# A change to a kernel

A Trainium2 kernel in raw Bass. Each change is traced through the code before it is run; then its result is given, and at the end why.

## The inputs

The reference program's inputs, by name, type and shape:

~~~text
x: float32 [1, 256, 256]
ctx_768: float32 [1, 4096, 192]
L0_xattn_Wq: float32 [256, 1024]
L0_xattn_Wk: float32 [192, 1024]
L0_xattn_Wv: float32 [192, 1024]
L0_xattn_Wo: float32 [1024, 256]
L0_xattn_bo: float32 [256]
L0_attn_w_attn: float32 [256, 288]
L0_attn_w_proj: float32 [256, 256]
L0_ffn_router_w: float32 [256, 8]
L0_ffn_router_b: float32 [8]
L0_ffn_routed_w1: float32 [8, 256, 128]
L0_ffn_routed_w3: float32 [8, 256, 128]
L0_ffn_routed_w2: float32 [8, 128, 256]
L0_ffn_shared_w1: float32 [2, 256, 128]
L0_ffn_shared_w3: float32 [2, 256, 128]
L0_ffn_shared_w2: float32 [2, 128, 256]
~~~

## The kernel

This version passes the check below. Parts that the changes do not touch are left out, as marked.

~~~python
from contextlib import ExitStack
import concourse.bass as bass
import numpy as np
from concourse import mybir
F32 = mybir.dt.float32
F16 = mybir.dt.float16
BF16 = mybir.dt.bfloat16
U32 = mybir.dt.uint32
ALU = mybir.AluOpType
ACT = mybir.ActivationFunctionType
AX_X = mybir.AxisListType.X
P = 128
N = 256
NQ = N // P
D = 256
DC = D // P
M = 4096
CD = 192
HEADS = 16
HD = 64
PAIRS = HEADS // 2
TILES = M // P
CHUNK = 512
CHUNKS = M // CHUNK
GROUP = 4
GROUPS = TILES // GROUP
RESTACK = 1024
RESTACKS = M // RESTACK
PROBS = 8
W_SCALE = 256.0
MAX_UNIT = 64.0
Q_SCALE = float(HD) ** -0.5
EPS = 1e-5
SHD = 16
SH8 = P // SHD
S_SCALE = float(SHD) ** -0.5
MASKED = -1e30
FILLS_0, FILLS = 4, 12
E = 8
ES = 2
EA = E + ES
H = 128
TE = NQ * EA
HEAD = 8
Q_STEP = 8
K_STEP = 9
MAX_STEP = 11
V_STEPS = (17, 19, 21, 23, 25, 29)
V_STEPS_FIRST = (17, 18, 19, 20, 22, 24, 27, 30)
M4_STEP = 27
ROWS_STEP = 29
MAXES = 2 * NQ * CHUNKS
IDENT_CONSTS, ZERO_CONSTS, QK_CONSTS, ALL_CONSTS = 6, 8, 10, 19
MAX_UNITS = float(np.array([MAX_UNIT] * 2, np.float16).view(np.float32)[0])
DVE_HI = (3, 5)
HI_LAG, LO_LAG = 2, 4
O_COLS = 2 * HD + 1
V_COLS = O_COLS + 1
P_SCALE = 64.0
POOL_K, POOL_V = 3, 7
COPIES = 4
A1, B1, A2, B2 = range(4)
def build(nc, x, ctx_main, ctx_tail, w_kv, w_q, w_o, bo, w_sq, w_sk, w_sv, w_proj, router_w,
          router_b, w1, w3, w2, out):
    with ExitStack() as stack:
        def sb(name, shape, dt):
            return stack.enter_context(nc.sbuf_tensor(name, shape, dt))
        def sem(name):
            return stack.enter_context(nc.semaphore(name))
# ... lines 70 to 111 left out
        head_rows = sb("head_rows", [P, SH8], F32)
# ... lines 113 to 119 left out
        sy = sb("sy", [P, NQ, D], F32)
        k_st_f32 = k_st[:, :, :].rearrange("p a m -> p (a m)").bitcast(F32)
        sp = k_st_f32[:, 0:12 * 512].rearrange("p (f n) -> p f n", n=512)
        sk_blocks = k_st_f32[:, 12 * 512:16 * 512].rearrange("p (h n) -> p h n", h=SH8)
        v_flat = v[:, :, :, :].rearrange("p t a n -> p (t a n)")
        yt = sb("yt", [P, DC, N], F32)
# ... lines 126 to 145 left out
        bank = [stack.enter_context(nc.psum_tensor(f"bank{i}", [P, 512], F32)) for i in range(8)]
        score_b = bank[0:2]
        out_b = (bank[2], bank[7])
        kv_b = bank[3:5]
        max_b = bank[5:7]
        x_loaded, bo_loaded, w_tail_loaded = sem("x_loaded"), sem("bo_loaded"), sem("w_tail_loaded")
        w2_loaded = sem("w2_loaded")
# ... lines 153 to 165 left out
        q_stacked = sem("q_stacked")
        scores_ready, probs_ready = sem("scores_ready"), sem("probs_ready")
        hi_ready, lo_ready = sem("hi_ready"), sem("lo_ready")
        lo_odd_ready = sem("lo_odd_ready")
        hi_weighed, lo_weighed = sem("hi_weighed"), sem("lo_weighed")
        out_taken, o_chain = sem("out_taken"), sem("o_chain")
        o_transposed, o_norm_t_ready = sem("o_transposed"), sem("o_norm_t_ready")
        copied = sem("copied")
        o_norm_ready, wo_ready, x_added = sem("o_norm_ready"), sem("wo_ready"), sem("x_added")
        var_ready, std_ready, xn_ready = sem("var_ready"), sem("std_ready"), sem("xn_ready")
        xt_psum, xt_ready = sem("xt_psum"), sem("xt_ready")
        sproj_ready, sproj_taken, sq_taken = sem("sproj_ready"), sem("sproj_taken"), sem("sq_taken")
        s_scores, s_neg, s_exp = sem("s_scores"), sem("s_neg"), sem("s_exp")
        s_pt, s_pt_hi, s_pt_lo, s_pv = sem("s_pt"), sem("s_pt_hi"), sem("s_pt_lo"), sem("s_pv")
        sy_ready, yt_psum, yt_ready, sproj_out = sem("sy_ready"), sem("yt_psum"), sem("yt_ready"), sem("sproj_out")
        var_tile_ready, inv_std_ready, xt3_psum, xt3_ready = sem("var_tile_ready"), sem("inv_std_ready"), sem("xt3_psum"), sem("xt3_ready")
        router_ready, gap_ready, gap_exp = sem("router_ready"), sem("gap_ready"), sem("gap_exp")
        h_ready, silu_ready, gated_ready = sem("h_ready"), sem("silu_ready"), sem("gated_ready")
        expert_out, expert_added = sem("expert_out"), sem("expert_added")
        dve_step = sem("dve_step")
        stored = sem("stored")
        block = stack.enter_context(nc.Block())
        def v_part(g, at):
            return v[:, GROUP * g:GROUP * (g + 1), :, at:at + HD].rearrange("p t a n -> p (t a) n")
        def kv_group(g):
            return kv_b[g % 2][:, :].rearrange("p (t n) -> p t n", n=HD)
        def raw_chunk(j):
            if j < 2:
                flat = probs[:, :, :].rearrange("p b n -> p (b n)")
            else:
                flat = v_f32
            at = (j % 2) * 2 * RESTACK
            return flat[:, at:at + RESTACK], flat[:, at + RESTACK:at + 2 * RESTACK]
        def wait_ctx_split(engine, j):
            engine.wait_ge(ctx_hi_ready, 2 * (j + 1))
            engine.wait_ge(ctx_lo_ready, min(j + 2, 4))
            if j > 0:
                engine.wait_ge(ctx_pool_lo, (1, 2, 4)[j - 1])
        def max_banks(former):
            return (*max_b,) if former else (*max_b, *score_b)
        def copy_buffer(m):
            return probs[:, PROBS - COPIES + m % COPIES, :]
        def wait_copy_used(engine, m):
            if m < CHUNKS - POOL_K:
                engine.wait_ge(k_lo_ready, POOL_K + m + 1)
            else:
                engine.wait_ge(v_lo_ready, POOL_K + m - CHUNKS + 1)
        def wait_lo(engine, p, t, last):
            if not last or t < HEAD:
                engine.wait_ge(lo_ready, p * TILES + t + 1)
            elif t % 2 == 0:
                engine.wait_ge(lo_ready, p * TILES + HEAD + (t - HEAD) // 2 + 1)
            else:
                engine.wait_ge(lo_odd_ready, (t - HEAD) // 2 + 1)
        def tokens(first, count):
            return slice(first, first + count)
        last_wo_b = (kv_b[0], out_b[0])
        def fill(f):
            if f < FILLS_0:
                return f // 2, 0, 4 * (f % 2), 4, P
            f -= FILLS_0
            return f // 4, 1, 2 * (f % 4), 2, 2 * P
        def gated(e):
            return ctx_hi[:, :].bitcast(F32)[:, (e % 16) * P:(e % 16 + 1) * P]
        def spt_of(f):
            if f < 8:
                both = v_flat[:, f * 1024:(f + 1) * 1024]
            else:
                both = (k_hi, k_lo)[(f - 8) // 2][:, ((f - 8) % 2) * 1024:((f - 8) % 2 + 1) * 1024]
            return both[:, 0:512], both[:, 512:1024]
        def repeated(ap, n):
            return ap.rearrange("p (a m) -> p a m", a=1).broadcast_to([ap.shape[0], n, ap.shape[1]])
        @block.sync
        def _(sp_q):
            sp_q.dma_start(x_in[:, :, :], x.rearrange("(h p) d -> p h d", p=P)).then_inc(x_loaded, 16)
            sp_q.dma_start(kv_raw[:, :], w_kv[0]).then_inc(kv_loaded, 16)
            def load_ctx(j):
                sl = tokens(RESTACK * j, RESTACK)
                main, tail = raw_chunk(j)
                sp_q.dma_start(main, ctx_main[:, sl]).then_inc(ctx_loaded[j], 16)
                sp_q.dma_start(tail[0:HD, :], ctx_tail[:, sl]).then_inc(ctx_loaded[j], 16)
                sp_q.dma_start(tail[HD:P, :], ctx_tail[:, sl]).then_inc(ctx_loaded[j], 16)
            load_ctx(0)
            sp_q.dma_start(q_raw[:, :, :], w_q[0]).then_inc(q_loaded, 16)
            load_ctx(1)
            sp_q.dma_start(bo_all[:, :], bo.rearrange("(a d) -> a d", a=1).broadcast_to([P, D])).then_inc(bo_loaded, 16)
            load_ctx(2)
            load_ctx(3)
# ... lines 254 to 257 left out
            def restack(g, parts, former_scores=None):
                sp_q.wait_ge(k_lo_ready, parts)
                sp_q.wait_ge(k_hi_ready, parts)
                if former_scores is not None:
                    sp_q.wait_ge(scores_ready, former_scores)
                sl = tokens(RESTACK * g, RESTACK)
                for rows, to, which, part in (
                    (slice(0, HD), slice(0, HD), A1, k_hi), (slice(0, HD), slice(0, HD), A2, k_hi),
                    (slice(HD, P), slice(HD, P), B1, k_hi), (slice(HD, P), slice(HD, P), B2, k_hi),
                    (slice(0, HD), slice(HD, P), A1, k_lo), (slice(HD, P), slice(0, HD), B1, k_lo),
                ):
                    sp_q.dma_start(k_st[to, which, sl], part[rows, sl]).then_inc(restacked[g], 16)
# ... lines 270 to 285 left out
                def now(value):
                    return sp_q.snap(sp_q.to_reg(value))
# ... lines 288 to 313 left out
            def const(ins):
                made[0] += 1
                ins.then_inc(consts, 1)
                pool.wait_ge(consts, made[0])
# ... lines 318 to 366 left out
            def step(p, t, first=False):
                pool.wait_ge(hi_ready, p * TILES + t + 1)
                if not first:
                    pool.wait_ge(lo_weighed, p * TILES + t + 1 - PROBS)
                pool.tensor_tensor(probs_lo[:, t % PROBS, :], probs[:, t % PROBS, :], probs_hi[:, t % PROBS, :],
                                   ALU.subtract).then_inc(lo_ready, 1)
# ... lines 373 to 381 left out
            def inverse_std(h, count):
                pool.wait_ge(var_tile_ready, count)
                pool.tensor_tensor(inv_std[:, h:h + 1], mean_var[:, h, 1:2], minus_half[:, :],
                                   ALU.pow).then_inc(inv_std_ready, 1)
# ... lines 386 to 392 left out
        def _(act):
# ... lines 394 to 397 left out
            def split_ctx(j):
                act.wait_ge(ctx_loaded[j], 48)
                sl = tokens(RESTACK * j, RESTACK)
                main, tail = raw_chunk(j)
                act.copy(ctx_hi[:, sl], main).then_inc(ctx_hi_ready, 1)
                act.copy(ctx_st[:, sl], tail).then_inc(ctx_hi_ready, 1)
            def step(p, t, first=False, last=False):
                act.wait_ge(scores_ready, p * TILES + t + 1)
                if not first:
                    wait_lo(act, p, t - PROBS, last)
                act.activation(probs[:, t % PROBS, :], score_b[t % 2][:, :], ACT.Exp).then_inc(probs_ready, 1)
                if last or (not first and t in DVE_HI):
                    return
                if not first:
                    act.wait_ge(hi_weighed, p * TILES + t + 1 - PROBS)
                    if t - 1 in DVE_HI:
                        act.wait_ge(hi_ready, p * TILES + t)
                act.activation(probs_hi[:, t % PROBS, :], score_b[t % 2][:, :], ACT.Exp).then_inc(hi_ready, 1)
            def copy(m, psum):
                if m == 0:
                    wait_ctx_split(act, 1)
                if m >= COPIES:
                    wait_copy_used(act, m - COPIES)
                act.activation(copy_buffer(m), psum[:, :], ACT.Copy, scale=1.0 / W_SCALE).then_inc(copied, 1)
            def prepare(n, t, former=True):
                if K_STEP <= t < K_STEP + CHUNKS:
                    c = t - K_STEP
                    act.wait_ge(kv_ready, n * (CHUNKS + GROUPS) + c + 1)
                    if former:
                        act.wait_ge(restacked[c // 2], n * 96)
# ... lines 428 to 433 left out
                if t in steps:
                    values(n, steps.index(t), former)
            def values(n, g, former=True):
                act.wait_ge(kv_ready, n * (CHUNKS + GROUPS) + CHUNKS + g + 1)
                if former:
                    act.wait_ge(lo_weighed, (n - 1) * TILES + GROUP * (g + 1))
                elif g == 0:
                    wait_ctx_split(act, RESTACKS - 1)
                act.activation(v_part(g, HD), kv_group(g), ACT.Copy, scale=1.0 / W_SCALE).then_inc(v_hi_ready, 1)
                if not former and g < POOL_V:
                    copy(CHUNKS - POOL_K + g, kv_b[g % 2])
# ... lines 445 to 454 left out
            with act.Fori(0, PAIRS - 1) as i:
                for t in range(HEAD, TILES):
                    step(i, t)
                    prepare(i + 1, t)
                values(i + 1, GROUPS - 2)
                for t in range(HEAD):
                    step(i + 1, t)
                    if t == 3:
                        values(i + 1, GROUPS - 1)
            for t in range(HEAD, TILES):
                step(PAIRS - 1, t, last=True)
            def take_queries(c, psum, made):
                act.wait_ge(sproj_ready, made)
                act.activation(sq[:, c, :], psum[:, 0:N], ACT.Copy, scale=S_SCALE).then_inc(sq_taken, 1)
            take_queries(0, kv_b[1], 2)
            for f in range(FILLS + 2):
                if f >= 2:
                    act.wait_ge(s_pt, f - 1)
                    act.copy(spt_of(f - 2)[0], bank[3 + f % 2][:, :]).then_inc(s_pt_hi, 1)
                if f < FILLS:
                    _, _, _, heads, keys = fill(f)
                    act.wait_ge(s_neg, f + 1)
                    for h in range(heads):
                        last = act.activation(sp[:, f, h * keys:(h + 1) * keys],
                                              bank[f % 3][:, h * keys:(h + 1) * keys], ACT.Exp,
                                              bias=sneg[:, f, h:h + 1])
                    last.then_inc(s_exp, 1)
                if f == 1:
                    take_queries(1, bank[5], 3)
            for s in range(TE):
                act.wait_ge(h_ready, s + 1)
                if s >= 2:
                    act.wait_ge(gated_ready, s - 1)
                act.activation(act_h[:, s % 2, :], bank[s % 3][:, 0:P], ACT.Silu).then_inc(silu_ready, 1)
        @block.vector
        def _(dve):
            chain = [0]
            def link(ins):
                chain[0] += 1
                ins.then_inc(dve_step, 1)
                dve.wait_ge(dve_step, chain[0])
            def split_weights(n, former=True):
                dve.wait_ge(kv_loaded, n * 16 + 16)
                if former:
                    dve.wait_ge(kv_ready, n * (CHUNKS + GROUPS))
                dve.tensor_scalar(kv_hi[:, :], kv_raw[:, :], W_SCALE, None, ALU.mult).then_inc(w_split, 1)
                dve.wait_ge(w_split, n * 2 + 1)
                dve.scalar_tensor_tensor(kv_lo[:, :], kv_raw[:, :], W_SCALE, kv_hi[:, :],
                                         ALU.mult, ALU.subtract).then_inc(w_split, 1)
            dve.wait_ge(x_loaded, 16)
            for h in range(NQ):
# ... lines 506 to 510 left out
            for h in range(NQ):
                dve.tensor_scalar(xn[:, h, :], x_in[:, h, :], mean_var[:, h, 0:1], inv_std[:, h:h + 1],
                                  ALU.subtract, ALU.mult).then_inc(xn_ready, 1)
            split_weights(0, False)
            dve.wait_ge(xt_psum, 1)
            dve.tensor_copy(xt[:, :, :].rearrange("p c n -> p (c n)"), out_b[0][:, :]).then_inc(xt_ready, 1)
            def split_ctx(j):
                sl = tokens(RESTACK * j, RESTACK)
                dve.wait_ge(ctx_loaded[j], 48)
                dve.wait_ge(ctx_hi_ready, 2 * j + 1)
                main, tail = raw_chunk(j)
                dve.tensor_tensor(ctx_lo[:, sl], main, ctx_hi[:, sl], ALU.subtract).then_inc(ctx_lo_ready, 1)
                if j == 0:
                    dve.wait_ge(ctx_hi_ready, 2)
                    dve.tensor_tensor(ctx_st[HD:P, sl], tail[HD:P, :], ctx_st[HD:P, sl],
                                      ALU.subtract).then_inc(ctx_lo_ready, 1)
            def split_queries(n, former=True):
                dve.wait_ge(q_ready, n + 1)
                if former:
                    dve.wait_ge(max_ready, n * MAXES)
                    dve.wait_ge(q_stacked, n * 6)
                dve.tensor_scalar(q_nat[:, 0, :], kv_b[1][:, 0:N], Q_SCALE, None, ALU.mult).then_inc(q_taken, 1)
                dve.wait_ge(q_taken, n * 2 + 1)
                dve.scalar_tensor_tensor(q_nat[:, 1, :], kv_b[1][:, 0:N], Q_SCALE, q_nat[:, 0, :],
                                         ALU.mult, ALU.subtract).then_inc(q_taken, 1)
            def prepare(n, t, former=True):
                if t == Q_STEP:
                    split_weights(n, former)
                    split_queries(n, former)
                def part_max(j):
                    dve.wait_ge(max_ready, n * MAXES + j + 1)
                    if former and j == 0:
                        dve.wait_ge(max4_ready, n)
                    dve.tensor_reduce(max_part[:, j % 4, j // 4:j // 4 + 1], max_banks(former)[j % len(max_banks(former))][:, :], AX_X,
                                      ALU.max).then_inc(max_taken, 1)
# ... lines 546 to 550 left out
                if K_STEP <= t < K_STEP + (CHUNKS if former else POOL_K):
# ... lines 552 to 556 left out
                    dve.scalar_tensor_tensor(k_lo[:, sl], kv_b[c % 2][:, :], 1.0 / W_SCALE, k_hi[:, sl],
                                             ALU.mult, ALU.subtract).then_inc(k_lo_ready, 1)
                if former and t - 1 in V_STEPS:
                    values(n, V_STEPS.index(t - 1))
                if maxes and former:
                    part_max(2 * (t - MAX_STEP) + 1)
                if t == M4_STEP:
# ... lines 564 to 569 left out
                    dve.tensor_scalar(neg_max[:, :], max4[:, :], -1.0 / MAX_UNIT, float(np.log(P_SCALE)) / MAX_UNIT,
                                      ALU.mult, ALU.add).then_inc(neg_max_ready, 1)
            def values(n, g):
                dve.wait_ge(v_hi_ready, n * GROUPS + g + 1)
                dve.scalar_tensor_tensor(v_part(g, 0), kv_group(g), 1.0 / W_SCALE, v_part(g, HD),
                                         ALU.mult, ALU.subtract).then_inc(v_lo_ready, 1)
            def stack_queries(n, former=True):
                if former:
                    dve.wait_ge(scores_ready, n * TILES)
                dve.wait_ge(q_taken, n * 2 + 2)
                dve.tensor_copy(q_st[0:HD, A1:B2 + 1:2, :], q_nat[0:HD, :, :]).then_inc(q_stacked, 1)
                dve.tensor_copy(q_st[HD:P, B1:B2 + 1:2, :], q_nat[HD:P, :, :]).then_inc(q_stacked, 1)
                dve.tensor_copy(q_st[HD:P, A1, :], q_nat[0:HD, 0, :]).then_inc(q_stacked, 1)
                dve.tensor_copy(q_st[0:HD, B1, :], q_nat[HD:P, 0, :]).then_inc(q_stacked, 1)
                dve.wait_ge(rows_ready, n + 1)
                dve.tensor_copy(q_st[HD:HD + 1, A2, :], max_b[0][HD:HD + 1, 0:N]).then_inc(q_stacked, 1)
                dve.tensor_copy(q_st[0:1, B2, :], max_b[0][0:1, 0:N]).then_inc(q_stacked, 1)
            def take_output(p):
                dve.wait_ge(lo_weighed, p * TILES + TILES)
                dve.wait_ge(x_added, p + 1)
                for a in range(2):
                    dve.tensor_copy(o_parts[:, a, :, :].rearrange("p h n -> p (h n)"),
                                    out_b[a][:, 0:NQ * O_COLS]).then_inc(out_taken, 1)
            def normalise(p):
                dve.wait_ge(out_taken, 2 * p)
                dve.reciprocal(inv_sum[:, :, :, :], o_parts[:, :, :, 2 * HD:2 * HD + 1]).then_inc(o_chain, 1)
                dve.tensor_tensor(o_both[:, :, :, :], o_parts[:, :, :, HD:2 * HD], o_parts[:, :, :, 0:HD],
                                  ALU.add).then_inc(o_chain, 1)
                dve.wait_ge(o_chain, 2 * p)
                dve.wait_ge(x_added, p)
                for a in range(2):
                    ins = dve.tensor_tensor(o_norm[:, :, a, :], o_both[:, a, :, :],
                                            inv_sum[:, a, :, :].broadcast_to([P, NQ, HD]), ALU.mult)
                ins.then_inc(o_norm_ready, 1)
            def take_transposed(p):
                dve.wait_ge(o_transposed, p)
                dve.tensor_copy(o_norm_t[:, :], kv_b[0][:, 0:N]).then_inc(o_norm_t_ready, 1)
            def add_output(p):
                dve.wait_ge(wo_ready, p)
                dve.wait_ge(x_added, p)
                dve.tensor_tensor(xs[:, :, :].rearrange("p h d -> p (h d)"), kv_b[1][:, :],
                                  xs[:, :, :].rearrange("p h d -> p (h d)"), ALU.add).then_inc(x_added, 1)
# ... lines 612 to 662 left out
            def add_and_measure(h, psum):
                link(dve.tensor_tensor(xs[:, h, :], psum[:, 0:D], xs[:, h, :], ALU.add))
                link(dve.bn_stats(stats[:, h, :], xs[:, h, :]))
                link(dve.bn_aggr(mean_var[:, h, :], stats[:, h, :]))
                dve.tensor_scalar(mean_var[:, h, 1:2], mean_var[:, h, 1:2], EPS, None,
                                  ALU.add).then_inc(var_tile_ready, 1)
            def normalise_tile(h, count):
                dve.wait_ge(inv_std_ready, count)
                dve.tensor_scalar(xn[:, h, :], xs[:, h, :], mean_var[:, h, 0:1], inv_std[:, h:h + 1],
                                  ALU.subtract, ALU.mult).then_inc(xn_ready, 1)
            def take_tile(to, h, psum, psum_ready, count, taken):
                dve.wait_ge(psum_ready, count)
                dve.tensor_copy(to[:, :, h * P:(h + 1) * P],
                                psum[:, 0:DC * P].rearrange("p (c n) -> p c n", c=DC)).then_inc(taken, 1)
            dve.wait_ge(x_added, PAIRS)
            for h in range(NQ):
                dve.wait_ge(wo_ready, PAIRS + h)
                add_and_measure(h, last_wo_b[h])
            for h in range(NQ):
                normalise_tile(h, h + 1)
            for h in range(NQ):
                take_tile(xt, h, bank[h], xt_psum, 2 + h, xt_ready)
            dve.wait_ge(sproj_ready, 1)
            dve.wait_ge(consts, ALL_CONSTS)
            dve.tensor_tensor(sk_blocks[:, :, :], repeated(max_b[0][:, 0:N], SH8),
                              head_rows[:, :].rearrange("p (h a) -> p h a", a=1).broadcast_to([P, SH8, N]),
                              ALU.mult).then_inc(sproj_taken, 1)
            dve.memset(sv_hi[:, :, SHD:SHD + 1], 1.0)
            dve.memset(sv_lo[:, :, SHD:SHD + 1], 0.0).then_inc(sproj_taken, 1)
            def take_values():
                dve.wait_ge(sproj_ready, 4)
                sv_psum = max_b[1][:, 0:NQ * SHD].rearrange("p (h n) -> p h n", h=NQ)
                link(dve.tensor_copy(sv_hi[:, :, 0:SHD], sv_psum))
                dve.tensor_tensor(sv_lo[:, :, 0:SHD], sv_psum, sv_hi[:, :, 0:SHD], ALU.subtract).then_inc(sproj_taken, 1)
            def negative_maxima(f):
                heads = fill(f)[3]
                dve.wait_ge(s_scores, f + 1)
                link(dve.tensor_reduce(smax[:, f, 0:heads], bank[f % 3][:, :].rearrange("p (h k) -> p h k", h=heads),
                                       AX_X, ALU.max))
                dve.tensor_scalar(sneg[:, f, 0:heads], smax[:, f, 0:heads], -1.0, float(np.log(P_SCALE)),
                                  ALU.mult, ALU.add).then_inc(s_neg, 1)
            def take_transposes(f):
                hi, lo = spt_of(f)
                dve.wait_ge(s_pt_hi, f + 1)
                dve.tensor_tensor(lo, bank[3 + f % 2][:, :], hi, ALU.subtract).then_inc(s_pt_lo, 1)
            def head_outputs(h):
                dve.wait_ge(s_pv, (FILLS_0, FILLS)[h])
                o = bank[6 + h][:, 0:HEADS * (SHD + 1)].rearrange("p (g n) -> p g n", n=SHD + 1)
                link(dve.reciprocal(sinv[:, h, :], o[:, :, SHD]))
                dve.tensor_tensor(sy[:, h, :].rearrange("p (g n) -> p g n", n=SHD), o[:, :, 0:SHD],
                                  sinv[:, h, :].rearrange("p (g a) -> p g a", a=1).broadcast_to([P, HEADS, SHD]),
                                  ALU.mult).then_inc(sy_ready, 1)
            def top_two(h):
                dve.wait_ge(router_ready, h + 1)
                link(dve.tensor_tensor(logits[:, h, :], bank[6][:, 0:E], router_b_sb[:, :], ALU.add))
                link(dve.max(top8[:, h, :], logits[:, h, :]))
                link(dve.max_index(top_at[:, h, :], top8[:, h, :], logits[:, h, :]))
                dve.tensor_copy(top_no[:, h, :], top_at[:, h, 0:2])
                dve.tensor_tensor(gap[:, h:h + 1], top8[:, h, 1:2], top8[:, h, 0:1], ALU.subtract).then_inc(gap_ready, 1)
            def gate_values(h):
                dve.wait_ge(gap_exp, h + 1)
                link(dve.tensor_scalar(e_gap1[:, h:h + 1], e_gap[:, h:h + 1], 1.0, None, ALU.add))
                link(dve.reciprocal(gate12[:, h, 0:1], e_gap1[:, h:h + 1]))
                link(dve.tensor_tensor(gate12[:, h, 1:2], gate12[:, h, 0:1], e_gap[:, h:h + 1], ALU.mult))
            def spread_gates(h):
                for k, to in enumerate((first_gate, second_gate)):
                    ins = dve.tensor_scalar(to[:, h, :], expert_no[:, :], top_no[:, h, k:k + 1], gate12[:, h, k:k + 1],
                                            ALU.is_equal, ALU.mult)
                link(ins)
                link(dve.tensor_tensor(gates[:, h, :], first_gate[:, h, :], second_gate[:, h, :], ALU.add))
            for f in range(FILLS + 2):
# ... lines 734 to 738 left out
                    take_transposes(f - 2)
                if f == FILLS_0 + 3:
                    head_outputs(0)
                if f == FILLS_0 + 4:
                    take_tile(yt, 0, bank[5], yt_psum, 1, yt_ready)
                if f == FILLS_0 + 5:
                    dve.wait_ge(sproj_out, 1)
                    add_and_measure(0, bank[5])
                if f == FILLS_0 + 6:
                    normalise_tile(0, NQ + 1)
                if f == FILLS_0 + 7:
                    take_tile(xt, 0, bank[5], xt3_psum, 1, xt3_ready)
            head_outputs(1)
            def gate_up(s):
                dve.wait_ge(silu_ready, s + 1)
                dve.tensor_tensor(gated(s), bank[s % 3][:, P:2 * P], act_h[:, s % 2, :], ALU.mult).then_inc(gated_ready, 1)
            def add_expert(s):
                h, e = s // EA, s % EA
                dve.wait_ge(expert_out, s + 1)
                o = bank[3 + s % 2][:, 0:D]
                if e < E:
                    ins = dve.scalar_tensor_tensor(xs[:, h, :], o, gates[:, h, e:e + 1], xs[:, h, :], ALU.mult, ALU.add)
                else:
                    ins = dve.tensor_tensor(xs[:, h, :], o, xs[:, h, :], ALU.add)
                ins.then_inc(expert_added, 1)
                dve.wait_ge(expert_added, s + 1)
            gate_up(0)
            top_two(0)
            gate_up(1)
            take_tile(yt, 1, bank[5], yt_psum, 2, yt_ready)
            gate_values(0)
            gate_up(2)
            spread_gates(0)
            for s in range(TE):
                add_expert(s)
                if s + 3 < TE:
                    gate_up(s + 3)
                if s == 0:
                    dve.wait_ge(sproj_out, 2)
                    add_and_measure(1, bank[5])
                if s == 1:
                    normalise_tile(1, NQ + 2)
                if s == 2:
                    take_tile(xt, 1, bank[5], xt3_psum, 2, xt3_ready)
                if s == 4:
                    top_two(1)
                if s == 5:
                    gate_values(1)
                if s == 6:
                    spread_gates(1)
        @block.tensor
        def _(pe):
            def transposes(to, src, ready, count, done):
                pe.wait_ge(ready, count)
                for c in range(DC):
                    for h in range(NQ):
                        ins = pe.transpose(to[:, c * N + h * P:c * N + (h + 1) * P], src[:, h, c * P:(c + 1) * P], ident[:, :])
                ins.then_inc(done, 1)
            def keep_warm(products, psum):
                for _ in range(products):
                    pe.matmul(psum[:, 0:P], ident_h[:, :], ident_h[:, :], start=True, stop=True)
# ... lines 800 to 803 left out
            def wait_values(groups, pairs=0):
                pe.wait_ge(v_hi_ready, pairs * GROUPS + groups)
                pe.wait_ge(v_lo_ready, pairs * GROUPS + groups)
            def queries(n, former=True):
                pe.wait_ge(q_loaded, n * 16 + 16)
                if former:
                    pe.wait_ge(x_added, n)
                    wait_values(0, n)
                else:
                    pe.wait_ge(xt_ready, 1)
                for c in range(DC):
                    ins = pe.matmul(kv_b[1][:, 0:N], q_raw[:, c, :], xt[:, c, :], start=(c == 0), stop=(c == DC - 1))
                ins.then_inc(q_ready, 1)
            def five(main, tail):
                return ((kv_hi, main, ctx_hi), (kv_hi, main, ctx_lo), (kv_lo, main, ctx_hi),
                        (kv_hi, tail, ctx_st), (kv_lo, tail, ctx_st))
            def keys(n, c, former=True):
# ... lines 821 to 833 left out
                ins.then_inc(kv_ready, 1)
            def values(n, g, former=True):
                if not former:
                    pe.wait_ge(copied, CHUNKS - POOL_K + g - 1)
                elif g < 2:
                    pe.wait_ge(k_lo_ready, n * CHUNKS + CHUNKS - 1 + g)
                else:
                    wait_values(g - 1, n)
                for j in range(GROUP):
                    for s, (w, at, data) in enumerate(five(2 * P, 3 * P)):
                        ins = pe.matmul(kv_b[g % 2][:, j * P:(j + 1) * P], data[:, tokens(P * (GROUP * g + j), P)],
                                        w[:, at:at + P], start=(s == 0), stop=(s == 4))
                ins.then_inc(kv_ready, 1)
            def max_scores(n, j, former=True):
                h, a, c = j % 2, (j // 2) % 2, j // 4
                if a == 0 and h == 0:
                    pe.wait_ge(k_hi_ready, n * CHUNKS + c + 1)
                if j == 0:
                    pe.wait_ge(q_taken, n * 2 + 1)
                banks = len(max_banks(former))
                if j >= banks or former:
                    pe.wait_ge(max_taken, n * MAXES + j - banks + 1)
                r = slice(HD * a, HD * a + HD)
                pe.matmul(max_banks(former)[j % banks][:, :], q_nat[r, 0, h * P:(h + 1) * P], k_hi[r, tokens(CHUNK * c, CHUNK)],
                          start=True, stop=True).then_inc(max_ready, 1)
            def max_rows(n):
                pe.wait_ge(neg_max_ready, n + 1)
                pe.wait_ge(q_taken, n * 2 + 2)
                for a, row in ((0, HD), (1, 0)):
                    for h in range(NQ):
                        ins = pe.matmul(max_b[0][row:row + 1, h * P:(h + 1) * P], neg_max[:, a * 2 + h:a * 2 + h + 1],
                                        ident_h[:, :], start=True, stop=True)
                ins.then_inc(rows_ready, 1)
# ... lines 867 to 886 left out
            def scores(p, t, first=False, last=False):
                if not first or t >= 2:
                    pe.wait_ge(probs_ready if last and t - 2 >= HEAD else hi_ready, p * TILES + t - 1)
                if t % 8 == 0:
                    pe.wait_ge(restacked[t // 8], p * 96 + 96)
                if t == 0:
                    pe.wait_ge(q_stacked, p * 6 + 6)
                sl = tokens(P * t, P)
                for k, (one, two) in enumerate(((A1, A2), (B1, B2))):
                    o = score_b[t % 2][:, k * N:(k + 1) * N]
                    pe.matmul(o, k_st[:, one, sl], q_st[:, one, :], start=True, stop=False)
                    ins = pe.matmul(o, k_st[:, two, sl], q_st[:, two, :], start=False, stop=True)
                ins.then_inc(scores_ready, 1)
            def weigh_hi(p, t, first=False):
                pe.wait_ge(hi_ready, p * TILES + t + 1)
                if t % GROUP == 0:
                    wait_values(t // GROUP + 1, p)
                for a in range(2):
                    if t == 0 and not first:
                        pe.wait_ge(out_taken, 2 * p - 1 + a)
                    for h in range(NQ):
                        at = a * N + h * P
                        ins = pe.matmul(out_b[a][:, h * O_COLS:(h + 1) * O_COLS], probs_hi[:, t % PROBS, at:at + P],
                                        v[:, t, a, 0:O_COLS], start=(t == 0 and h == 0), stop=False)
                ins.then_inc(hi_weighed, 1)
            def weigh_lo(p, t, last=False):
                wait_lo(pe, p, t, last)
                for a in range(2):
                    for h in range(NQ):
                        at = a * N + h * P
                        ins = pe.matmul(out_b[a][:, h * O_COLS + HD:(h + 1) * O_COLS],
                                        probs_lo[:, t % PROBS, at:at + P], v[:, t, a, HD:O_COLS],
                                        start=False, stop=(t == TILES - 1 and h == NQ - 1))
                ins.then_inc(lo_weighed, 1)
            def transpose_output(p, last_values):
                pe.wait_ge(o_norm_ready, p)
                wait_values(-1, last_values)
                for h in range(NQ):
                    ins = pe.transpose(kv_b[0][:, h * P:(h + 1) * P], o_norm[:, h, :, :].rearrange("p a n -> p (a n)"),
                                       ident[:, :])
                ins.then_inc(o_transposed, 1)
            def project_output(p, last_values):
                pe.wait_ge(o_norm_t_ready, p)
                wait_values(0, last_values)
                pe.wait_ge(o_loaded, p * 16)
                for h in range(NQ):
                    ins = pe.matmul(kv_b[1][:, h * D:(h + 1) * D], o_norm_t[:, h * P:(h + 1) * P], o_raw[:, :],
                                    start=True, stop=True)
                ins.then_inc(wo_ready, 1)
# ... lines 936 to 947 left out
            def weigh(p, t, last=False):
                weigh_hi(p, t - HI_LAG)
                weigh_lo(p, t - LO_LAG, last)
            with pe.Fori(0, PAIRS - 1) as i:
                for t in range(HEAD, TILES):
                    scores(i, t)
                    prepare(i + 1, t, lambda: weigh(i, t))
                values(i + 1, GROUPS - 2)
                weigh_hi(i, TILES - 2)
                weigh_lo(i, TILES - 4)
                weigh_lo(i, TILES - 3)
                for t in range(HEAD):
                    scores(i + 1, t)
                    if t == 0:
                        values(i + 1, GROUPS - 1)
                        weigh_hi(i, TILES - 1)
                        weigh_lo(i, TILES - 2)
                    if t == 1:
                        weigh_lo(i, TILES - 1)
                    if t == 4:
                        transpose_output(i + 1, i + 2)
                    if t == 6:
                        project_output(i + 1, i + 2)
                    if t >= HI_LAG:
                        weigh_hi(i + 1, t - HI_LAG)
                    if t >= LO_LAG:
                        weigh_lo(i + 1, t - LO_LAG)
            for t in range(HEAD, TILES):
                scores(PAIRS - 1, t, last=True)
                weigh(PAIRS - 1, t, True)
            weigh_hi(PAIRS - 1, TILES - 2)
            weigh_hi(PAIRS - 1, TILES - 1)
            for t in range(TILES - LO_LAG, TILES):
                weigh_lo(PAIRS - 1, t, True)
            keep_warm(34, max_b[1])
            transpose_output(PAIRS, PAIRS)
            keep_warm(12, max_b[1])
            pe.wait_ge(o_norm_t_ready, PAIRS)
            pe.wait_ge(o_loaded, PAIRS * 16)
            for h in range(NQ):
                pe.matmul(last_wo_b[h][:, 0:D], o_norm_t[:, h * P:(h + 1) * P], o_raw[:, :],
                          start=True, stop=True).then_inc(wo_ready, 1)
            def tile_transposes(psum, src, h, ready, count, done):
                pe.wait_ge(ready, count)
                for c in range(DC):
                    ins = pe.transpose(psum[:, c * P:(c + 1) * P], src[:, h, c * P:(c + 1) * P], ident[:, :])
                ins.then_inc(done, 1)
            keep_warm(36, max_b[1])
            for h in range(NQ):
                tile_transposes(bank[h], xn, h, xn_ready, 3 + h, xt_psum)
            keep_warm(10, max_b[1])
            pe.wait_ge(xt_ready, 3)
            pe.wait_ge(w_tail_loaded, 16 * 8)
            pe.wait_ge(consts, ALL_CONSTS)
            for c in range(DC):
                ins = pe.matmul(max_b[0][:, 0:N], w_sk_sb[:, c, :], xt[:, c, :], start=(c == 0), stop=(c == DC - 1))
            ins.then_inc(sproj_ready, 1)
            def self_queries(f, psum):
                for c in range(DC):
                    ins = pe.matmul(psum[:, 0:N], w_sq_sb[:, c, f * P:(f + 1) * P], xt[:, c, :],
                                    start=(c == 0), stop=(c == DC - 1))
                ins.then_inc(sproj_ready, 1)
            def self_values():
                for h in range(NQ):
                    for c in range(DC):
                        ins = pe.matmul(max_b[1][:, h * SHD:(h + 1) * SHD], xt[:, c, h * P:(h + 1) * P],
                                        w_sv_sb[:, c, :], start=(c == 0), stop=(c == DC - 1))
                ins.then_inc(sproj_ready, 1)
            self_queries(0, kv_b[1])
            def self_scores(f):
                c, tile, h0, heads, nk = fill(f)
                pe.wait_ge(sproj_taken, 1)
                pe.wait_ge(sq_taken, c + 1)
                if f >= 3:
                    pe.wait_ge(s_exp, f - 2)
                pe.matmul(bank[f % 3][:, :], sq[:, c, tile * P:(tile + 1) * P], sk_blocks[:, h0:h0 + heads, 0:nk],
                          start=True, stop=False)
                diagonal = bank[f % 3][:, :].rearrange("p (h k) -> p h k", h=heads)[:, :, nk - P:nk]
                pe.matmul(diagonal, ident_b[:, :], diag4[:, 0:heads, :], start=False, stop=True).then_inc(s_scores, 1)
            def self_transposes(f):
                pe.wait_ge(s_exp, f + 1)
                if f >= 2:
                    pe.wait_ge(s_pt_lo, f - 1)
                for b in range(4):
                    ins = pe.transpose(bank[3 + f % 2][:, b * P:(b + 1) * P], sp[:, f, b * P:(b + 1) * P], ident[:, :])
                ins.then_inc(s_pt, 1)
            def self_weigh(f):
                c, tile, h0, heads, nk = fill(f)
                hi, lo = spt_of(f)
                pe.wait_ge(s_pt_lo, f + 1)
                pe.wait_ge(sproj_taken, 3)
                for h in range(heads):
                    at = (SH8 * c + h0 + h) * (SHD + 1)
                    o = bank[6 + tile][:, at:at + SHD + 1]
                    products = [(part, k, values_part) for k in range(nk // P)
                                for part, values_part in ((hi, sv_hi), (hi, sv_lo), (lo, sv_hi))]
                    for m, (part, k, values_part) in enumerate(products):
                        b = h * (nk // P) + k
                        ins = pe.matmul(o, part[:, b * P:(b + 1) * P], values_part[:, k, :],
                                        start=(m == 0), stop=(m == len(products) - 1))
                ins.then_inc(s_pv, 1)
            def self_project(h):
                pe.wait_ge(yt_ready, h + 1)
                for c in range(DC):
                    ins = pe.matmul(bank[5][:, 0:D], yt[:, c, h * P:(h + 1) * P], w_proj_sb[:, c, :],
                                    start=(c == 0), stop=(c == DC - 1))
                ins.then_inc(sproj_out, 1)
            def route(h):
                pe.wait_ge(xt3_ready, h + 1)
                if h == 1:
                    pe.wait_ge(gap_ready, 1)
                for c in range(DC):
                    ins = pe.matmul(bank[6][:, 0:E], xt[:, c, h * P:(h + 1) * P], router_w_sb[:, c, :],
                                    start=(c == 0), stop=(c == DC - 1))
                ins.then_inc(router_ready, 1)
            def expert_up(s):
                h, e = s // EA, s % EA
                if s < 3:
                    pe.wait_ge(s_exp, FILLS - 2 + s)
                else:
                    pe.wait_ge(gated_ready, s - 2)
                if e == 0:
                    pe.wait_ge(xt3_ready, h + 1)
                for k, w in enumerate((w1_sb, w3_sb)):
                    for c in range(DC):
                        ins = pe.matmul(bank[s % 3][:, k * P:(k + 1) * P], w[:, e, c, :], xt[:, c, h * P:(h + 1) * P],
                                        start=(c == 0), stop=(c == DC - 1))
                ins.then_inc(h_ready, 1)
            def expert_down(s):
                pe.wait_ge(gated_ready, s + 1)
                if s >= 2:
                    pe.wait_ge(expert_added, s - 1)
                pe.matmul(bank[3 + s % 2][:, 0:D], gated(s), w2_sb[:, s % EA, :],
                          start=True, stop=True).then_inc(expert_out, 1)
            for f in range(FILLS + 3):
                if f < FILLS:
                    self_scores(f)
                if f == 1:
                    self_queries(1, bank[5])
                    self_values()
                if 1 <= f <= FILLS:
                    self_transposes(f - 1)
                if f >= 3:
                    self_weigh(f - 3)
                if f == FILLS_0 + 4:
                    tile_transposes(bank[5], sy, 0, sy_ready, 1, yt_psum)
                if f == FILLS_0 + 5:
                    self_project(0)
                if f == FILLS_0 + 7:
                    tile_transposes(bank[5], xn, 0, xn_ready, 5, xt3_psum)
                if f == FILLS:
                    pe.wait_ge(w2_loaded, 16)
                    route(0)
                if f >= FILLS:
                    expert_up(f - FILLS)
            tile_transposes(bank[5], sy, 1, sy_ready, 2, yt_psum)
            for s in range(TE):
                expert_down(s)
                if s + 3 < TE:
                    expert_up(s + 3)
                if s == 0:
                    self_project(1)
                if s == 2:
                    tile_transposes(bank[5], xn, 1, xn_ready, 6, xt3_psum)
                if s == 4:
                    route(1)
def kernel(**inputs):
    import concourse.bacc as _bacc
    from concourse import mybir as _mybir
    from concourse.bass_utils import run_bass_kernel_spmd as _run
    a = {k: np.asarray(v) for k, v in inputs.items()}
    def by_pair(w):
        w = w.reshape(w.shape[0], PAIRS, P).transpose(1, 0, 2)
        return np.concatenate([w, w[-1:]], axis=0)
    wk, wv = by_pair(a["L0_xattn_Wk"]), by_pair(a["L0_xattn_Wv"])
    w_attn = a["L0_attn_w_attn"]
    arrays = {
        "x": a["x"][0],
        "ctx_main": a["ctx_768"][0].T[0:P],
        "ctx_tail": a["ctx_768"][0].T[P:CD],
        "w_kv": np.concatenate([part for w in (wk, wv) for part in (w[:, 0:P], np.concatenate([w[:, P:CD]] * 2, axis=1))], axis=2),
        "w_q": by_pair(a["L0_xattn_Wq"]).reshape(PAIRS + 1, DC, P, P).transpose(0, 2, 1, 3),
        "w_o": a["L0_xattn_Wo"].reshape(PAIRS, P, D),
        "bo": a["L0_xattn_bo"],
        "w_sq": w_attn[:, 0:D],
        "w_sk": np.concatenate([w_attn[:, D:D + SHD]] * SH8, axis=1),
        "w_sv": w_attn[:, D + SHD:D + 2 * SHD],
        "w_proj": a["L0_attn_w_proj"],
        "router_w": a["L0_ffn_router_w"],
        "router_b": a["L0_ffn_router_b"],
        "w1": np.concatenate([a["L0_ffn_routed_w1"], a["L0_ffn_shared_w1"]], axis=0),
        "w3": np.concatenate([a["L0_ffn_routed_w3"], a["L0_ffn_shared_w3"]], axis=0),
        "w2": np.concatenate([a["L0_ffn_routed_w2"], a["L0_ffn_shared_w2"]], axis=0),
    }
    arrays = {f"in_{k}": np.ascontiguousarray(v) for k, v in arrays.items()}
    nc = _bacc.Bacc("TRN2", target_bir_lowering=False, num_devices=1)
    args = [nc.dram_tensor(k, v.shape, _mybir.dt.from_np(v.dtype), kind="ExternalInput").ap() for k, v in arrays.items()]
    out = nc.dram_tensor("out", (N, D), F32, kind="ExternalOutput").ap()
    build(nc, *args, out)
    r = _run(nc, [arrays], core_ids=[0])
    return r.results[0]["out"].reshape(1, N, D)
~~~

## The check

Each version is built for the chip and then run in the instruction-level simulator with its race detector on. The run must end, and the outputs must be finite and agree with the reference within bounds. A version can fail by a data race, a semaphore race, a deadlock, NaN or inf, wrong values, a read of memory that it has not written, or a refusal by the build. The simulator fills memory that was never written with NaN and refuses most reads of bytes that still belong to an earlier tile.

## Change 1, to the kernel above

~~~diff
--- before.py
+++ after.py
@@ -175,6 +175,7 @@
         var_ready, std_ready, xn_ready = sem("var_ready"), sem("std_ready"), sem("xn_ready")
         xt_psum, xt_ready = sem("xt_psum"), sem("xt_ready")
         sproj_ready, sproj_taken, sq_taken = sem("sproj_ready"), sem("sproj_taken"), sem("sq_taken")
+        sk_ready = sem("sk_ready")
         s_scores, s_neg, s_exp = sem("s_scores"), sem("s_neg"), sem("s_exp")
         s_pt, s_pt_hi, s_pt_lo, s_pv = sem("s_pt"), sem("s_pt_hi"), sem("s_pt_lo"), sem("s_pv")
         sy_ready, yt_psum, yt_ready, sproj_out = sem("sy_ready"), sem("yt_psum"), sem("yt_ready"), sem("sproj_out")
@@ -684,9 +685,10 @@
                 take_tile(xt, h, bank[h], xt_psum, 2 + h, xt_ready)
             dve.wait_ge(sproj_ready, 1)
             dve.wait_ge(consts, ALL_CONSTS)
-            dve.tensor_tensor(sk_blocks[:, :, :], repeated(max_b[0][:, 0:N], SH8),
-                              head_rows[:, :].rearrange("p (h a) -> p h a", a=1).broadcast_to([P, SH8, N]),
-                              ALU.mult).then_inc(sproj_taken, 1)
+            for h0, h1, k0, k1 in ((0, SH8 // 2, 0, P), (SH8 // 2, SH8, 0, P), (0, SH8, P, N)):
+                dve.tensor_tensor(sk_blocks[:, h0:h1, k0:k1], repeated(max_b[0][:, k0:k1], h1 - h0),
+                                  head_rows[:, h0:h1].rearrange("p (h a) -> p h a", a=1).broadcast_to([P, h1 - h0, k1 - k0]),
+                                  ALU.mult).then_inc(sk_ready, 1)
             dve.memset(sv_hi[:, :, SHD:SHD + 1], 1.0)
             dve.memset(sv_lo[:, :, SHD:SHD + 1], 0.0).then_inc(sproj_taken, 1)
             def take_values():
@@ -748,7 +750,6 @@
                     normalise_tile(0, NQ + 1)
                 if f == FILLS_0 + 7:
                     take_tile(xt, 0, bank[5], xt3_psum, 1, xt3_ready)
-            head_outputs(1)
             def gate_up(s):
                 dve.wait_ge(silu_ready, s + 1)
                 dve.tensor_tensor(gated(s), bank[s % 3][:, P:2 * P], act_h[:, s % 2, :], ALU.mult).then_inc(gated_ready, 1)
@@ -763,9 +764,9 @@
                 ins.then_inc(expert_added, 1)
                 dve.wait_ge(expert_added, s + 1)
             gate_up(0)
+            head_outputs(1)
             top_two(0)
             gate_up(1)
-            take_tile(yt, 1, bank[5], yt_psum, 2, yt_ready)
             gate_values(0)
             gate_up(2)
             spread_gates(0)
@@ -774,17 +775,19 @@
                 if s + 3 < TE:
                     gate_up(s + 3)
                 if s == 0:
+                    take_tile(yt, 1, bank[5], yt_psum, 2, yt_ready)
+                if s == 1:
                     dve.wait_ge(sproj_out, 2)
                     add_and_measure(1, bank[5])
-                if s == 1:
+                if s == 2:
                     normalise_tile(1, NQ + 2)
-                if s == 2:
+                if s == 3:
                     take_tile(xt, 1, bank[5], xt3_psum, 2, xt3_ready)
-                if s == 4:
+                if s == 5:
                     top_two(1)
-                if s == 5:
+                if s == 6:
                     gate_values(1)
-                if s == 6:
+                if s == 7:
                     spread_gates(1)
         @block.tensor
         def _(pe):
@@ -959,10 +962,10 @@
                 for t in range(HEAD):
                     scores(i + 1, t)
                     if t == 0:
-                        values(i + 1, GROUPS - 1)
                         weigh_hi(i, TILES - 1)
                         weigh_lo(i, TILES - 2)
                     if t == 1:
+                        values(i + 1, GROUPS - 1)
                         weigh_lo(i, TILES - 1)
                     if t == 4:
                         transpose_output(i + 1, i + 2)
@@ -1016,7 +1019,7 @@
             self_queries(0, kv_b[1])
             def self_scores(f):
                 c, tile, h0, heads, nk = fill(f)
-                pe.wait_ge(sproj_taken, 1)
+                pe.wait_ge(sk_ready, min(f + 1, 2) if tile == 0 else 3)
                 pe.wait_ge(sq_taken, c + 1)
                 if f >= 3:
                     pe.wait_ge(s_exp, f - 2)
@@ -1035,7 +1038,7 @@
                 c, tile, h0, heads, nk = fill(f)
                 hi, lo = spt_of(f)
                 pe.wait_ge(s_pt_lo, f + 1)
-                pe.wait_ge(sproj_taken, 3)
+                pe.wait_ge(sproj_taken, 2)
                 for h in range(heads):
                     at = (SH8 * c + h0 + h) * (SHD + 1)
                     o = bank[6 + tile][:, at:at + SHD + 1]
@@ -1085,10 +1088,10 @@
                 if f == 1:
                     self_queries(1, bank[5])
                     self_values()
+                if f >= 3:
+                    self_weigh(f - 3)
                 if 1 <= f <= FILLS:
                     self_transposes(f - 1)
-                if f >= 3:
-                    self_weigh(f - 3)
                 if f == FILLS_0 + 4:
                     tile_transposes(bank[5], sy, 0, sy_ready, 1, yt_psum)
                 if f == FILLS_0 + 5:
@@ -1100,16 +1103,17 @@
                     route(0)
                 if f >= FILLS:
                     expert_up(f - FILLS)
-            tile_transposes(bank[5], sy, 1, sy_ready, 2, yt_psum)
             for s in range(TE):
                 expert_down(s)
                 if s + 3 < TE:
                     expert_up(s + 3)
                 if s == 0:
+                    tile_transposes(bank[5], sy, 1, sy_ready, 2, yt_psum)
+                if s == 1:
                     self_project(1)
-                if s == 2:
+                if s == 3:
                     tile_transposes(bank[5], xn, 1, xn_ready, 6, xt3_psum)
-                if s == 4:
+                if s == 5:
                     route(1)
 def kernel(**inputs):
     import concourse.bacc as _bacc
~~~

### Trace

1. Hunks, in the diff's order.
 - Adds semaphore `sk_ready`.
 - Vector: one multiply into `sk_blocks`, reading `max_b[0]` (bank 5), becomes three, each adding 1 to `sk_ready`. `sproj_taken` loses one increment.
 - Vector: `head_outputs(1)` (bank 7) moves behind `gate_up(0)`.
 - Vector: `take_tile(yt, 1)`, `add_and_measure(1)`, `normalise_tile(1)`, the `xt` tile, `top_two(1)`, `gate_values(1)` and `spread_gates(1)` each run later.
 - Tensor, pair loop: `values(i + 1, GROUPS - 1)` (bank 4) moves from t=0 to t=1.
 - `self_scores` waits on `sk_ready` at 1, 2 or 3. `self_weigh` waits for `sproj_taken` 2 instead of 3.
 - `self_weigh(f - 3)` goes before `self_transposes(f - 1)`.
 - Tensor tail: the `sy` transposes, `self_project(1)`, `xn` transposes and `route(1)` each move later.

2. Do the three pieces cover `sk_blocks`? They write heads 0:4 keys 0:128, heads 4:8 keys 0:128, and heads 0:8 keys 128:256, which is the whole [P, 8, 256]. The operands have matching shapes [P, h1-h0, 128], with one PSUM input and one SBUF input. `head_rows` is [P, 8], covered by `consts` at `ALL_CONSTS`.

3. Does each fill wait for what it reads? `fill(0)` = (0, 0, 0, 4, 128) reads heads 0:4 and waits for 1. `fill(1)` reads heads 4:8 and waits for 2. Fills 2 and 3 read heads 0:4 and 4:8 and wait for `min(f + 1, 2)` = 2. From f=4 on, nk=256 and the wait is 3. The reads of `sk_blocks` are all covered.

4. The old wait `pe.wait_ge(sproj_taken, 1)` also told the tensor engine that Vector had finished reading bank 5. Who next writes bank 5? `max_b = bank[5:7]`, so `max_b[0]` is `bank[5]`. The tensor loop at f=1 runs `self_scores(1)` and then `self_queries(1, bank[5])`, whose matmuls write `psum[:, 0:N]`, columns 0:256 of bank 5.

5. Tensor waits in order before that write, after the key projection: `self_queries(0, kv_b[1])` has none. `self_scores(0)` has `sk_ready` 1 and `sq_taken` 1. `self_scores(1)` has `sk_ready` 2 and `sq_taken` 1, and `if f >= 3` is false. `self_queries` itself contains no wait. So the greatest value required is `sk_ready` 2.

6. The third multiply reads `max_b[0][:, 128:256]` and is the one that raises `sk_ready` to 3. Could another wait order it? `sq_taken` 1 comes from ScalarE's `take_queries(0, kv_b[1], 2)`, which waits only for `sproj_ready` 2, a tensor increment. ScalarE's s_exp is not waited on by the tensor engine until `self_transposes(0)`, after `self_queries(1, bank[5])`. `sk_ready` 3 is first required at f=4. No path leads from the third multiply to the bank 5 write. Vector reads columns 128:256 while TensorE may write the same bytes.

7. Do durations matter? The third piece covers 1024 elements per partition against 512 for each of the first two. TensorE needs only two score matmuls between the release at 2 and the queries. The Trainium skill's PSUM page says a TensorE write and a VectorE read of one bank and quadrant at the same time raise a collision and are not arbitrated. The overlap is unordered whatever the timing.

8. Remaining places. `sproj_taken`: the memset gives 1 and `take_values` gives 2. `self_weigh` waiting for 2 thus covers both `sv_hi`/`sv_lo` and the read of `max_b[1]` (bank 6) before fill 0's output overwrites it. The call site of `take_values` is left out, so its place is not guessed.

9. Weigh before transposes: at f=3, `self_weigh(0)` needs `s_pt_lo` 1, from `take_transposes(0)` at Vector f=2, which needs `self_transposes(0)` at tensor f=1. At f=14, `self_weigh(11)` needs `s_pt_lo` 12, from transposes 11 issued at f=12. No cycle shows in printed lines.

10. Pair loop: at t=1 `values(i+1, 7)` precedes `weigh_lo(i, 31)`. It requires `wait_values(6, n)`, groups 0 to 5 of the next pair taken. ScalarE reads bank 4 for group 7 only after step t=3, with `kv_ready` and `lo_weighed` at the end of the pair. Scores 2 and 3 are issued after t=1 and need only `hi_ready`. `transpose_output` at t=4 and `project_output` at t=6 keep their value waits, and the latter's `wait_values(0, i+2)` protects bank 4. The Vector order for this stretch is left out.

11. Tail: `gate_up(0)` needs `expert_up(0)` at f=12, which needs `s_exp` 10 and `xt3_ready` 1, both earlier. `head_outputs(1)` waits for `s_pv` 12 from f=14, which does not depend on it. Tensor s=0 transposes `sy` 1 after `sy_ready` 2, and Vector takes it at s=0.
 Tensor s=1 projects after `yt_ready` 2, and Vector adds at s=1 and normalises at s=2. Tensor s=3 transposes after `xn_ready` 6, and Vector takes it at s=3. `route(1)` at s=5 meets `top_two(1)` at s=5. Gates for tile 1 are spread at s=7, before `add_expert(10)`. `expert_up(10)` at s=7 finds `xt3_ready` 2. Bank 5 accesses alternate with waits, and this part closes.

12. Weighing: the tail and pair loop close on printed lines. The certain fault is the lost ordering on bank 5, between the third multiply's read of `max_b[0][:, P:N]` and `self_queries(1, bank[5])`. It is unordered on every schedule, so the race detector is expected to report a data race there first. Wrong values in head keys 128:256 would be only a consequence.

Verdict before the run: it fails with a data race (chance of passing: 4 in 100).

### Result

The version failed with a data race.

~~~text
PsumBankConflict: PSUM bank conflict (core 0): PE WRITE(bank5) and the earlier DVE READ(bank5) both use PSUM bank 5, partitions 0-31, and nothing orders them: the earlier instruction is DVE instruction #611 and engine PE is only synchronized with DVE instructions through #610.
Prior Instruction I-1841 : DVE TensorTensor out=[dt.float32@k_st_set+6272:[[8192, 128], [256, 8], [1, 128]]] in=[dt.float32@bank5_set+128:[[512, 128], [0, 8], [1, 128]], dt.float32@head_rows_set:[[8, 128], [1, 8], [0, 128]]] op=AluOpType.mult  update:S[sk_ready]++1
Current Instruction I-4124 :  PE Matmult out=[dt.float32@bank5_set:[[512, 128], [1, 256]]] in=[dt.float32@xt_set:[[512, 128], [1, 256]], dt.float32@w_sq_sb_set+128:[[512, 128], [1, 128]]] start_tensor_calc=True stop_tensor_calc=False tile_size=(128, 128) tile_position=(0, 0) 
~~~

## Trying a fix

Step 6 found it: DVE #611 is the third multiply, reading `bank5_set+128`; PE I-4124 is the first matmul of `self_queries(1, bank[5])`, synchronized only through #610, `sk_ready` 2. Requiring `sk_ready` 3 immediately before that write closes it and keeps the early release of fills 0 and 1.

~~~diff
--- before.py
+++ after.py
@@ -1087,4 +1087,5 @@
                     self_scores(f)
                 if f == 1:
+                    pe.wait_ge(sk_ready, 3)
                     self_queries(1, bank[5])
                     self_values()
~~~

The three multiplies raise `sk_ready` to exactly 3, and none waits for a tensor instruction after the key projection, so the new wait orders the bank 5 read and can add no cycle. `self_values()` follows it, writing bank 6. The moved tail keeps its paired waits on printed lines. The remaining risk is a hidden fault in the left-out Vector code around the moved `values(i + 1, GROUPS - 1)` or `take_values`, which seems small. Chance of passing: 89 in 100.

The patched version passed the check.

The pass confirms that `sk_ready` 3 before `self_queries(1, bank[5])` orders the bank 5 pair; it was not run on a chip. The patch cures the fault. It gives up some overlap: `self_values()`, which writes bank 6, now also follows the third piece. Fills 2 and 3 already did: `self_transposes(0)` stands before them and waits for `s_exp` 1, whose exponential waits for `s_neg` 1, which Vector raises behind the third piece. The moved hunks passed together, so none is proven alone, and the forecast about the left-out Vector lines was a guess.

## Why change 1 failed

Before the change one multiply held every read of the key projection in `max_b[0]`, so `pe.wait_ge(sproj_taken, 1)` in `self_scores(0)` also protected the later reuse of the bank. The rule is the one on the Trainium skill's PSUM page: two engines in one bank and quadrant at once are not arbitrated. A chip could be harmed when they overlap, by a collision error and wrong keys. Not run.

The trace in hindsight. The forecast was right. Steps 4 to 6 decided it: they name bank 5, the greatest wait of 2 and the unordered third multiply. Step 9 took Vector's `take_transposes(0)` at f=2 with its condition left out, and steps 8 and 10 marked left-out Vector lines. The patched version keeps every hunk of the change, including `self_weigh` before `self_transposes`, the moved `values(i + 1, GROUPS - 1)` and the tail order. Its pass agrees with what steps 8 to 11 found there.

To carry over. When one producer instruction is split and consumers wait for only some pieces, check every later write to the PSUM bank that the pieces read: the old full wait may also have guarded the reuse of that bank.
